# A change to a kernel

A Trainium2 kernel in raw Bass. Each change is traced through the code before it is run; then its result is given, and at the end why.

## The inputs

The reference program's inputs, by name, type and shape:

~~~text
x: float32 [6250, 128]
src: int32 [106250]
dst: int32 [106250]
edge_weight: float32 [106250]
L0_gnn_W1l: float32 [128, 128]
L0_gnn_b1l: float32 [128]
L0_gnn_W1r: float32 [128, 128]
L0_gnn_W2l: float32 [128, 128]
L0_gnn_b2l: float32 [128]
L0_gnn_W2r: float32 [128, 128]
L1_gnn_W_conv: float32 [128, 64]
L1_gnn_b_conv: float32 [64]
L1_gnn_W_lin: float32 [64, 128]
L1_gnn_b_lin: float32 [128]
L2_gnn_W1: float32 [128, 128]
L2_gnn_b1: float32 [128]
L2_gnn_W2: float32 [128, 128]
L2_gnn_b2: float32 [128]
L3_gnn_batch_ptr: int32 [11]
L3_gnn_W: float32 [3, 4, 128, 128]
L3_gnn_bias: float32 [3, 128]
L3_gnn_gamma: float32 [3, 128]
L3_gnn_beta: float32 [3, 128]
~~~

## The kernel

This version passes the check below. Parts that the changes do not touch are left out, as marked.

~~~python
import concourse.bass as bass
from concourse import mybir
from contextlib import ExitStack
import itertools
F32 = mybir.dt.float32
I32 = mybir.dt.int32
BF16 = mybir.dt.bfloat16
F32R = mybir.dt.float32r
ALU = mybir.AluOpType
ACT = mybir.ActivationFunctionType
P = 128
N, D, E = 6250, 128, 106250
D1 = 64
TILES = -(-N // P)
LAST = N - (TILES - 1) * P
CHUNKS = 832
STEPS = CHUNKS + TILES - 1
CG = 7
FULL = E // P
REST = E - FULL * P
NQ = 16
AHEAD = 32
RING = 64
SUB = 8
BATCH = 4
BODY = 16
GT = 7
GROUPS = TILES // GT
PAD_DST = 1 << 20
EPS = 1e-5
HOPS = 3
LAYERS = 3
LINKS = 16
STAGES = 5
assert RING >= AHEAD + 32 and RING >= NQ + TILES - 1 and STEPS % BODY == 0
assert CHUNKS % RING == 0 and TILES % GT == 0
CHP = 36
STP = CHP
MIX = 16
BIAS = 16
RB = 3
RS = 24
PB = 4
HB = 3
WIN = 64
LOWS = [min(max((15 * c - 56) >> 1, 0), 2 * P - WIN) for c in range(CHP)]
LEAD, TRAIL = 6, 8
GAP = 4
SLOTS = 6
UNIT = 4
ZQ = 2
NEAR = 40
WIDE = 680
WALK = 15
STG = 14
SOON = 3
assert STP % HB == 0 and RS % HB == 0 and 2 * MIX + 4 == CHP
KINDS = [0, 1, 2, 3, 4] + ["hop1", "hop2", "hop3"] * LAYERS
class Split:
# ... lines 60 to 69 left out
        order = [(-(-sum(dense[:k + 1]) * TILES * self.beats // self.mm) - 1, 0, self.ns + self.starts[k], w, k)
                 for k, w in enumerate(dense)]
        order += [(self.beat_of(sum(sparse[:q + 1]) // 2 * STP // HB - 1), 1, sum(sparse[:q]), w, q)
                  for q, w in enumerate(sparse)]
        self.order = sorted(order)
# ... lines 75 to 83 left out
    def place_of(self, m):
        k = sum(self.starts[i] * TILES <= m for i in range(1, len(self.dense)))
        return k, m - self.starts[k] * TILES
    def beat_of(self, batch):
        return self.lead + batch * (self.beats - self.lead - self.trail) // self.batches
    def batches_by(self, beat):
        return sum(self.beat_of(i) <= beat for i in range(self.batches))
    def batches_at(self, beat):
        return [i for i in range(self.batches) if self.beat_of(i) == beat]
    def groups_at(self, beats, beat):
        return [r for r in range(self.ng) if beats[r] == beat]
    def group(self, pair):
        q = 0
        while sum(self.sparse[:q + 1]) <= 2 * pair:
            q += 1
        return q
WHOLE = Split([], [4] * 11 + [3, 2])
LATE = Split([4, 4, 4, 4], [4] * 7 + [3, 2], 9, -2, last=2)
SPLITS = [WHOLE] * STAGES + [LATE] * (STG - STAGES)
CUTS = [0, 2, 7, 11, len(WHOLE.dense)]
NC = len(CUTS) - 1
AHEAD_OF_ROWS = 90
class Lanes:
    def __init__(self, chunk0, chunk1, lo, hi):
        self.edge0, self.lane, self.lo, self.hi = chunk0 * P, chunk1 - chunk0, lo, hi
        self.width = NEAR + self.lane + NEAR + 1
        assert NEAR < self.lane and (not chunk0 or self.lane <= self.edge0)
LISTS = [Lanes(chunk0, chunk1, 4 * CUTS[i] * P, min(4 * CUTS[i + 1] * P, N))
         for i, (chunk0, chunk1) in enumerate(((0, 143), (130, 483), (469, 755), (741, CHUNKS)))]
LISTS.append(Lanes(265, CHUNKS, LATE.ns * P, N))
LOADS = 6 * (NC - 1) + 10 + 2 * NC
MORE_LOADS = 15
FROM = [SPLITS[max(a - 1, 0)] for a in range(STG)]
GROUP0 = [sum(p.ng for p in SPLITS[:a]) for a in range(STG + 1)]
BATCH0 = [sum(p.batches for p in SPLITS[:a]) for a in range(STG + 1)]
PAIR0 = [sum(p.pairs for p in SPLITS[:a]) for a in range(STG + 1)]
BEAT0 = [sum(p.beats for p in SPLITS[:a]) for a in range(STG + 1)]
UNIT0 = [sum(len(SPLITS[i].dense) * FROM[i].ng for i in range(a)) for a in range(STG + 1)]
DENSE = [(a, k) for a in range(STG) for k in range(len(SPLITS[a].dense))]
SPARSE = [(a, q) for a in range(STG) for q in range(len(SPLITS[a].sparse))]
DENSE_AT = {g: i for i, g in enumerate(DENSE)}
SPARSE_AT = {g: i for i, g in enumerate(SPARSE)}
MOST = max(p.pairs for p in SPLITS)
NS = TILES - 1
RBLOCKS = -(-((TILES + 1) // 2) // RB)
WBLOCKS = -(-MOST // RB)
PAIRS = (TILES + 1) // 2
EDGES = E + 66 * P
BOUNDS = [(max(0, 17 * P * n - 1500) // (P * P), min((17 * P * n + 1500) // (P * P), CG - 1)) for n in range(1, TILES)]
SPAN = CHP - WALK
WB = SPAN // HB
assert SPAN % HB == 0 and PB * HB * (WIN + P) <= 2 * (SPAN - 7) * P and SPAN >= MIX + 3 and SPAN >= BODY
assert RS + PB * HB <= CHP
AHEAD_UNITS = 6
CONVERTED = 4
RAW = 4
PASSED = len(WHOLE.dense)
def by_vector(a, k, u):
    if a == 2:
        return u % 2 == 1
    if k == PASSED - 1:
        return False
    return u in ((9, 11) if k == 0 else (1, 3, 5, 7))
BY_VECTOR = [by_vector(a, k, u) for a in range(STAGES) for k in range(PASSED) for u in range(PASSED)]
VECTOR_BY = [0] + list(itertools.accumulate(BY_VECTOR))
SCALAR_BY = [n - v for n, v in enumerate(VECTOR_BY)]
SUMS, TURN, MIX, HIDE = 1, 3, 5, 5
def ending(n):
    return [divmod(n, PASSED * PASSED)[0:1] + (n // PASSED % PASSED,)] if 0 <= n < UNIT0[STAGES] and n % PASSED == PASSED - 1 else []
def pace(a, c):
    p = SPLITS[a]
    m = p.beat_of(c // HB) * p.mm // p.beats
    k, m = p.place_of(min(m, p.mm - 1))
    ends = itertools.accumulate(o[3] * p.dense[k] for o in FROM[a].order)
    return k * FROM[a].ng + sum(e <= m for e in ends) - AHEAD_UNITS
def turning(beat):
    return [(a, r) for a in range(STAGES, STG) if 0 <= beat - BEAT0[a] < 2 * SPLITS[a].beats
            for r in range(SPLITS[a].ng) if BEAT0[a] + SPLITS[a].turns[r] == beat]
def unit_turn(a, k, u):
    return UNIT0[a] + k * FROM[a].ng + u
def ln_turn(a, r):
    return sum(SPLITS[i].ng for i in (1, 2, 4, 7, 10) if i < a) + (r * 2 if a == STG - 1 else r)
def xo_turn(a, r):
    return sum(SPLITS[i].ng for i in (4, 7, 10) if i < a) + r
def turns_back(kind):
    return kind not in (3, 4, "hop3")
def turn_no(a, r):
    return sum(SPLITS[i].ng for i in range(a) if turns_back(KINDS[i])) + r
ROWS = ["L0_gnn_b1l", "L0_gnn_b2l", "L1_gnn_b_lin", "L2_gnn_b1", "L2_gnn_b2"]
SQUARE = ["L0_gnn_W1l", "L0_gnn_W1r", "L0_gnn_W2l", "L0_gnn_W2r"]
def program(nc, A, out):
    ctx = ExitStack()
    room_bytes, x_bytes, ring_bytes, hot_bytes = (SLOTS * UNIT * 256 + TILES * D) * 4, TILES * D * 4, CHP * D * 4, SPAN * P * 4
    x_at = nc.bump_sbuf(x_bytes + room_bytes + ring_bytes + hot_bytes)[0]
    room_at = x_at + x_bytes
    ring_at = room_at + room_bytes
    hot_at = ring_at + ring_bytes
    with ctx:
        def sb(name, shape, dt=F32):
            return ctx.enter_context(nc.sbuf_tensor(name, shape, dt))
        def pb(name, shape):
            return ctx.enter_context(nc.psum_tensor(name, shape, F32))
        def sem(name):
            return ctx.enter_context(nc.semaphore(name))
        tables = [nc.dram_tensor(f"table{i}", (TILES * P, D), F32, kind="Internal").ap() for i in range(2)]
        table = tables[0]
        dst_pad = nc.dram_tensor("dst_pad", (CG * P, P), F32, kind="Internal").ap()
        wgt_pad = nc.dram_tensor("wgt_pad", (CG * P, P), F32, kind="Internal").ap()
        src_pad = nc.dram_tensor("src_pad", (CG * P, P), F32, kind="Internal").ap()
        e_dst, e_src = (nc.dram_tensor(n, (EDGES,), I32, kind="Internal").ap() for n in ("e_dst", "e_src"))
        e_wgt = nc.dram_tensor("e_wgt", (EDGES,), F32, kind="Internal").ap()
        counts = nc.dram_tensor("counts", (len(WHOLE.dense) * P, TILES * 512), BF16, kind="Internal").ap()
        weights = nc.dram_tensor("weights", (len(LATE.dense) * P, TILES * 512), F32, kind="Internal").ap()
        x_kept = nc.dram_tensor("x_kept", (TILES, P, D), F32, kind="Internal").ap().rearrange("t p d -> p t d")
# ... lines 198 to 226 left out
        same = sb("same", [P, NC])
# ... lines 228 to 241 left out
        over = sb("over", [1, 2, NS])
        fits = sb("fits", [1, 5, PAIRS])
        fit = sb("fit", [1, 3])
        spare_i = sb("spare_i", [P, 3], I32)
        spare = sb("spare", [P, 2])
        off_f = sb("off_f", [P, 4, RBLOCKS])
        off_i = sb("off_i", [P, RBLOCKS], I32)
# ... lines 249 to 252 left out
        ring = rflat[:, 0:RING * D].rearrange("p (r d) -> p r d", d=D)
# ... lines 254 to 312 left out
        after = [3584 + 7 * sum(p.width for p in LISTS[:i]) for i in range(NC + 1)]
# ... lines 314 to 337 left out
        def names(text):
            return [sem(n) for n in text.split()]
# ... lines 340 to 352 left out
        zeroed_counts, zeroed_weights = ([sem(f"zeroed_{m}{i}") for i in range(ZQ)] for m in ("counts", "weights"))
# ... lines 354 to 369 left out
        DEG = STEPS
# ... lines 371 to 377 left out
            def step(self, a):
                return a * self.steps + (STEP0 + DEG)
            def added(self, a):
                return a * (self.steps + 1) + (ACC0 + DEG + 1)
            def built(self, a):
                return a * (self.steps // BATCH + 2) + (DEG // BATCH + 2)
        def ways(eng, name, fast_of, program_of):
            reg = eng.alloc_register(f"{name}_flag")
            eng.wait_ge(v_flag, 1)
            eng.load([reg], flag_i[0:1, 0:1])
            spread = eng.snap(reg, min_val=0, max_val=1)
            with eng.If(spread > 0):
                fast_of()
            with eng.Else():
                program_of(Way())
        def zero(eng, split, matrix_, zeroed, deep, begin, end):
            for i in range(begin, end):
                if i >= deep:
                    eng.wait_ge(zeroed[i % deep], i // deep * 16)
                g, h = divmod(i, 7)
                of = matrix_[min(g, len(split.dense) - 1) * P:(min(g, len(split.dense) - 1) + 1) * P, :]
                if split.dense[-1] > 1 or g < len(split.dense) - 1:
                    eng.dma_start(of[:, h * 3584:(h + 1) * 3584], zflat).then_inc(zeroed[i % deep], 16)
                else:
                    of = of.rearrange("p (b n) -> p b n", n=512)[:, h * 28:min(h * 28 + 28, TILES), 0:P]
                    eng.dma_start(of, zz[:, 0:min(28, TILES - h * 28), :]).then_inc(zeroed[i % deep], 16)
        def zero_short(eng, split, matrix_, zeroed, deep):
            for i in range(split.zeros_short):
                if i >= deep:
                    eng.wait_ge(zeroed[i % deep], i // deep * 16)
                g, h = divmod(i, 4)
                eng.dma_start(matrix_[g * P:(g + 1) * P, h * 6272:(h + 1) * 6272], zflat.bitcast(BF16)[:, 0:6272]
                              ).then_inc(zeroed[i % deep], 16)
        def wait_zeroed(eng, zeroed, deep, upto):
            for q in range(deep):
                eng.wait_ge(zeroed[q], (upto + deep - 1 - q) // deep * 16)
        def x_of(a):
            return hcur if a % 2 == 0 else acc
        def parts_of(a):
            return [x_high] if a == 2 else [x_high, x_low]
        def wait_converted(eng, n):
            if BY_VECTOR[n]:
                eng.wait_ge(vector_converted, VECTOR_BY[n + 1])
            else:
                eng.wait_ge(scalar_converted, SCALAR_BY[n + 1])
        def unit_columns(n):
            k, u = divmod(n % (PASSED * PASSED), PASSED)
            return WHOLE.dense[k] * WHOLE.dense[u] * P
        def tiles_v(a):
            return tables[a % 2].rearrange("(t p) d -> p t d", p=P)
        def stages(eng, way, stage_of):
            for a in range(STAGES):
                stage_of(way, a, a, None)
            with eng.Fori(0, LAYERS) as layer:
                for k in range(HOPS):
                    stage_of(way, layer * HOPS + (STAGES + k), "hop" + str(k + 1), layer)
        def scale_of(kind):
            return rcnt[:, :] if kind in (0, 1) else dinv[:, 0, :] if kind in (2, 3, 4) else dinv[:, 1, :]
        def uses_h(kind):
            return kind in (0, 1, "hop1")
# ... lines 438 to 442 left out
            def natural(nat, a):
                sp.dma_start(nat[:, 0:6, :], a[0:k6 * P].rearrange("(k p e) -> p k e", p=P, e=P)).then_inc(in_edges, 16)
                sp.dma_start(nat[0:FULL - k6, 6, :], a[k6 * P:FULL * P].rearrange("(p e) -> p e", e=P)).then_inc(in_edges, 16)
                sp.dma_start(nat[FULL - k6:FULL - k6 + 1, 6, 0:REST],
                             a[FULL * P:E].rearrange("(p e) -> p e", p=1)).then_inc(in_edges, 16)
# ... lines 448 to 480 left out
            def load_h():
                sp.dma_start(hcur[:, 0:TILES - 1, :],
                             A["x"][0:(TILES - 1) * P, :].rearrange("(t p) d -> p t d", p=P)).then_inc(in_h, 16)
                sp.dma_start(hcur[0:LAST, TILES - 1, :], A["x"][(TILES - 1) * P:N, :]).then_inc(in_h, 16)
# ... lines 485 to 563 left out
        def _(pool):
# ... lines 565 to 574 left out
            def scatter(which, i):
                m = (weights if which == NC else counts).rearrange("s (n a) -> (s n) a", a=1)
                pool.indirect_dma_start(
                    out=m, out_offset=bass.IndirectOffsetOnAxis(ap=lane_idx[which][:, i:i + 1], axis=0),
                    in_=lane_val[which][:, i:i + 1], in_offset=None).then_inc(scattered[which], 16)
# ... lines 580 to 587 left out
            for k, rows_, pad in blocks:
                n = min(RB * CHP, (PAIRS - 1 - k * RB) * CHP + MIX + 3)
                runs = pad.rearrange("(e a) -> e a", a=1)
                pool.indirect_dma_start(out=rows_[0:n, k, :], out_offset=None, in_=runs[:, :],
# ... lines 592 to 618 left out
            def whole(way):
                pool.wait_ge(scattered[0], AHEAD_OF_ROWS * 16)
                pool.wait_ge(pad_out, 48)
                pool.wait_ge(v_walk, 1)
                for k in range(CG):
                    for rows_, pad in ((dstep, dst_pad), (wstep, wgt_pad)):
                        pool.indirect_dma_start(out=rows_[:, k, :], out_offset=None, in_=pad[:, :],
                                                in_offset=bass.IndirectOffsetOnAxis(ap=chunk_idx[:, k:k + 1], axis=0)
                                                ).then_inc(walk_dma, 16)
                stages(pool, way, gather)
# ... lines 629 to 635 left out
                def lap(it, n):
                    for s in range(0, n, SUB):
                        pool.wait_ge(pe_step, way.step(a) + it * RING + (s + SUB - NQ))
                        if s % NQ == 0:
                            pool.wait_ge(idx_staged, a * (way.chunks // NQ) + it * (RING // NQ) + (s // NQ + 1))
                        pool.sem_inc(pool_go, 1)
                        for c in range(s, s + SUB):
                            pool.indirect_dma_start(out=ring[:, c, :], out_offset=None, in_=table[:, :],
                                                    in_offset=bass.IndirectOffsetOnAxis(ap=stage[:, c:c + 1], axis=0)
                                                    ).then_inc(landed[c % NQ], 16)
# ... lines 646 to 652 left out
        def _(act):
# ... lines 654 to 668 left out
            def root_degrees():
                act.wait_ge(v_steps, 2)
                act.activation(dtmp[:, :, :], dtmp[:, :, :], ACT.Sqrt).then_inc(a_deg, 1)
            def fast():
# ... lines 673 to 675 left out
                for n in range(1 - CONVERTED, UNIT0[STAGES] + 2 * PASSED):
                    if n + CONVERTED - 1 < UNIT0[STAGES] and not BY_VECTOR[n + CONVERTED - 1]:
                        converts(n + CONVERTED - 1)
                    for a, r in ending(n - 11):
                        if a == 1:
                            norm_turned_out(a, r)
                    for a, r in ending(n - 10):
                        if a == 2:
                            rooted(a, r)
                    for a, r in ending(n - 8):
                        if a == 1:
                            rooted(a, r)
                        if a == 4:
                            moved_out(a, r)
                    for a, r in ending(n - HIDE - 1):
                        if a == 2:
                            hidden_out(a, r)
                        if a == 4:
                            rooted(a, r)
                    for a, r in ending(n - TURN - 1):
                        if turns_back(KINDS[a]):
                            turned_out(a, r)
                    for a, r in ending(n - SUMS):
                        sums_out(a, r)
                for a in range(STAGES, STG):
# ... lines 701 to 717 left out
            def converts(n):
                act.wait_ge(raw_in[n % RAW], (n // RAW + 1) * 16)
                if n >= CONVERTED:
                    act.wait_ge(unit_used, n - CONVERTED + 1)
                cols = unit_columns(n)
                act.activation(converted[n % CONVERTED][:, 0:cols], raw[n % RAW][:, 0:cols], ACT.Copy).then_inc(scalar_converted, 1)
            def high_rows(a, batch):
                n = BATCH0[a] + batch
                (turn, slot), at = divmod(n * HB, RS), n % PB * HB
                if n >= PB:
                    act.wait_ge(batch_done, n - PB + 1)
                for i in range(HB):
                    act.wait_ge(chunk_in[slot + i], (turn + 1) * 16)
                    ins = act.activation(row_high[:, at + i, :], ring_f[:, slot + i, :], ACT.Copy,
                                         scale=f_wgt[:, batch * HB + i:batch * HB + i + 1])
                ins.then_inc(row_high_in, 1)
# ... lines 734 to 771 left out
            def hidden_out(a, r):
                w = SPLITS[a].order[r][3]
                act.wait_ge(f_h_ps, r + 1)
                act.activation(hT4[(GROUP0[a] + r) % 2][0:D1, 0:w, :].rearrange("p t d -> p (t d)"),
                               t_bank[1][0:D1, 0:w * P], ACT.Relu, bias=bc[:, :]).then_inc(f_h_done, 1)
            def rooted(a, r):
                w = SPLITS[a].order[r][3]
                act.wait_ge(f_var, ln_turn(a, r) + 1)
                act.activation(sd[:, 0:w], sd[:, 0:w], ACT.Sqrt).then_inc(f_sd, 1)
            def norm_turned_out(a, r):
                zT = zT4[(GROUP0[a] + r) % 2][:, 0:SPLITS[a].order[r][3], :].rearrange("p t d -> p (t d)")
                act.wait_ge(norm_ps, r + 1)
                act.activation(zT, t_bank[0][:, 0:SPLITS[a].order[r][3] * P], ACT.Copy).then_inc(norm_turned, 1)
# ... lines 785 to 808 left out
            def whole(way):
                root_degrees()
                stages(act, way, dense)
                with act.Fori(0, GROUPS) as g:
                    root(act, g + (3 + LAYERS) * GROUPS)
# ... lines 814 to 817 left out
                def quarter(a, it, q):
                    act.wait_ge(pe_step, way.step(a) + it * RING + ((q + 1) * NQ - RING))
                    act.sem_inc(act_go, 1)
                    act.activation(stage[:, q * NQ:(q + 1) * NQ], src_idx[:, bass.ds(it * RING + q * NQ, NQ)],
                                   ACT.Copy).then_inc(idx_staged, 1)
                def first_lap(a):
                    for q in range(RING // NQ):
                        quarter(a, 0, q)
# ... lines 826 to 835 left out
                def scaled(g):
                    for j in range(GT):
                        ins = act.activation(zin[:, j, :], acc[:, bass.ds(g * GT + j, 1), :], ACT.Copy,
                                             scale=scale[:, bass.ds(g * GT + j, 1)])
                    if uses_h(kind):
                        ins = act.activation(zin[:, GT:2 * GT, :], (xres if kind == 0 else hcur)[:, bass.ds(g * GT, GT), :],
                                             ACT.Copy)
                    ins.then_inc(z_ready, 1)
                def transposed(g):
                    act.wait_ge(zt_ps, a * GROUPS + g + 1)
                    act.sem_inc(act_go, 1)
                    for lo in range(0, n, 4):
                        hi = min(lo + 4, n)
                        last = act.activation(zT[:, lo:hi, :].rearrange("p t n -> p (t n)"),
                                              pT[:, lo * P:hi * P], ACT.Copy)
                    last.then_inc(zt_ready, 1)
                def hidden(g):
                    if kind == 2:
                        act.wait_ge(h64_ps, g + 1)
                        act.sem_inc(act_go, 1)
                        for lo, hi in ((0, 4), (4, 7)):
                            last = act.activation(zT[0:D1, GT + lo:GT + hi, :].rearrange("p t n -> p (t n)"),
                                                  pT[0:D1, lo * P:hi * P], ACT.Relu, bias=bc[:, :])
                        last.then_inc(h64_ready, 1)
                def norm(g):
                    first = {1: 0, 2: 1, 4: 2}.get(kind)
                    if first is not None:
                        root(act, first * GROUPS + g)
                    if kind == "hop3":
                        root(act, (layer + 3) * GROUPS + g)
# ... lines 866 to 881 left out
            def root(act, n):
                act.wait_ge(var_ready, n + 1)
                act.sem_inc(act_go, 1)
                act.activation(sd[:, :], sd[:, :], ACT.Sqrt).then_inc(sd_ready, 1)
            ways(act, "act", fast, whole)
        @block.tensor
        def _(pe):
# ... lines 889 to 902 left out
            def tables_and_degrees():
                pe.wait_ge(fast_rows, 2 * RBLOCKS * 16)
                pe.wait_ge(v_walk, 1)
                for k in range(RBLOCKS):
                    n = min(RB * CHP, (PAIRS - 1 - k * RB) * CHP + MIX + 3)
                    at = k // 4 * 512 + k % 4 * RB * CHP
                    pe.transpose(pwide[:, at:at + n], rows_df[0:n, k, :], ident[0:n, 0:n])
# ... lines 910 to 956 left out
            def step(way, a, it, j, gathers):
                if j % BATCH == 0:
                    pe.wait_ge(hot_ready, way.built(a) + it * (BODY // BATCH) + (j // BATCH + 1))
                    pe.wait_ge(acc_done, way.added(a) + it * BODY + (j - (BATCH - 1)))
                if gathers:
                    pe.wait_ge(landed[j % NQ], (a * (way.chunks // NQ) + it + j // NQ + 1) * 16)
                pe.sem_inc(pe_go, 1)
                slot = pe.snap(slots[j], min_val=0, max_val=RING - 1)
                pe.matmul(pstep[j // BATCH % 2][:, j % BATCH * D:(j % BATCH + 1) * D], hot[:, j, :],
                          ring[:, bass.ds(slot, 1), :], start=True, stop=True).then_inc(pe_step, 1)
            def load_slots(it):
                for q in range(0, BODY, 4):
                    pe.load(slots[q:q + 4], slot_row[0:1, bass.ds(it * (BODY) + q, 4)])
            def walk(way, a, gathers, lo, hi):
                with pe.Fori(lo, hi) as it:
                    load_slots(it)
                    for j in range(BODY):
                        step(way, a, it, j, gathers)
            def fast():
                tables_and_degrees()
                pe.wait_ge(parts_rdy, 1)
                for n in range(UNIT0[STAGES] + PASSED):
                    if n < UNIT0[STAGES]:
                        swept(n)
                    settled(n)
                for a in range(STAGES, STG):
                    p = SPLITS[a]
                    for b in range(p.beats):
                        for m in range(b * p.mm // p.beats, (b + 1) * p.mm // p.beats):
                            sweep(a, p, m)
                        posts(BEAT0[a] + b)
                        batches(BEAT0[a] + b)
                for b in range(LATE.turns[-1] - LATE.beats + 4):
                    posts(BEAT0[STG] + b)
                    batches(BEAT0[STG] + b)
            def swept(n):
                a, k, u = n // (PASSED * PASSED), n // PASSED % PASSED, n % PASSED
                w, first, nb = WHOLE.dense[k], WHOLE.order[u][2], WHOLE.order[u][3]
                at = DENSE_AT[a, k]
                bank, own = dense_bank[at % 2], KINDS[a] in (2, 3, 4)
                if u == 0 and at >= 2:
                    pe.wait_ge(z_done, at - 1)
                if k == 0 and a:
                    pe.wait_ge(x_rdy, GROUP0[a - 1] + u + 1)
                wait_converted(pe, n)
                for o in range(nb):
                    for i, part in enumerate(parts_of(a)):
                        last = u == PASSED - 1 and o == nb - 1 and i == len(parts_of(a)) - 1
                        ins = pe.matmul(bank[:, 0:w * P], part[:, first + o, :], converted[n % CONVERTED][:, o * w * P:(o + 1) * w * P],
                                        start=u == 0 and o == 0 and i == 0, stop=last and not own)
                if u == PASSED - 1 and own:
                    ins = selves(a, bank, WHOLE.starts[k], w)
                ins.then_inc(unit_used, 1)
            def settled(n):
                for a, r in ending(n - 12):
                    if a == 1:
                        narrowed(r)
                for a, r in ending(n - 10):
                    if a == 1:
                        normed(r)
                for a, r in ending(n - HIDE - 2):
                    if a == 2:
                        mixed(a, r)
                for a, r in ending(n - MIX):
                    if a in (0, 1):
                        mixed(a, r)
                    if a == 2:
                        hidden(a, r)
                for a, r in ending(n - TURN):
                    if turns_back(KINDS[a]):
                        turned(a, r)
                    else:
                        mixed(a, r)
            def batches(beat):
                for a in range(STAGES, STG):
                    p = SPLITS[a]
                    for batch in range(p.batches):
                        if BEAT0[a] + p.beat_of(batch) == beat:
                            for n in range(HB):
                                edges(a, p, batch, n)
            def normed(r):
                pe.wait_ge(norm_rdy, r + 1)
                for j in range(WHOLE.order[r][3]):
                    ins = pe.transpose(t_bank[0][:, j * P:(j + 1) * P], xres[:, WHOLE.order[r][2] + j, :], ident[:, :])
                ins.then_inc(norm_ps, 1)
            def narrowed(r):
                pe.wait_ge(norm_turned, r + 1)
                for j in range(WHOLE.order[r][3]):
                    ins = pe.matmul(t_bank[0][:, j * D1:(j + 1) * D1], zT4[(GROUP0[1] + r) % 2][:, j, :], wc[:, :],
                                    start=True, stop=True)
                ins.then_inc(narrow_ps, 1)
            def posts(beat):
                for g in turning(beat):
                    if turns_back(KINDS[g[0]]):
                        turned(*g)
                for g in turning(beat - 1):
                    mixed(*g)
            def sweep(a, p, m):
                k, done = p.place_of(m)
                w, at = p.dense[k], DENSE_AT[a, k]
                o, j = divmod(done, w)
                u = 0
                while o >= FROM[a].order[u][3]:
                    o -= FROM[a].order[u][3]
                    u += 1
                first, nb, n = FROM[a].order[u][2], FROM[a].order[u][3], unit_turn(a, k, u)
                slot = (n - UNIT0[STAGES]) % SLOTS
                bank = dense_bank[at % 2]
                begins, ends = done == 0, done == w * (TILES - 1)
                if begins and at >= 2:
                    b, kb = DENSE[at - 2]
# ... lines 1068 to 1078 left out
            def selves(a, bank, first, w):
                for i in range(w):
                    for k, part in enumerate(parts_of(a)):
                        ins = pe.matmul(bank[:, i * P:(i + 1) * P], part[:, first + i, :], ident_r[:, :], start=False,
                                        stop=i == w - 1 and k == len(parts_of(a)) - 1)
                return ins
# ... lines 1085 to 1122 left out
            def hidden(a, r):
                w = SPLITS[a].order[r][3]
                pe.wait_ge(f_zt_done, turn_no(a, r) + 1)
                for j in range(w):
                    ins = pe.transpose(t_bank[1][0:D1, j * P:(j + 1) * P], z4[:, j, 0:D1], ident[:, :])
                ins.then_inc(f_h_ps, 1)
            def mixed(a, r):
                G, w, kind = GROUP0[a] + r, SPLITS[a].order[r][3], KINDS[a]
                layer = (a - STAGES) // HOPS
                pe.wait_ge(z_done, G + 1)
                if uses_h(kind):
                    pe.wait_ge(f_zt_done, turn_no(a, r) + 1)
                if kind == 2:
                    pe.wait_ge(f_h_done, r + 1)
                if G >= 2:
                    pe.wait_ge(po_done, G - 1)
                for j in range(w):
                    o = o_bank[G % 2][:, j * P:(j + 1) * P]
                    z, h = zT4[G % 2][:, j, :], hT4[G % 2][:, j, :]
                    if kind in (0, 1):
                        pe.matmul(t_bank[1][:, j * P:(j + 1) * P], h, w0[:, 2 * kind + 1, :], start=True, stop=True)
                        ins = pe.matmul(o, z, w0[:, 2 * kind, :], start=True, stop=True)
                    elif kind == 2:
                        ins = pe.matmul(o, hT4[G % 2][0:D1, j, :], wlin[:, :], start=True, stop=True)
                    elif kind in (3, 4):
                        ins = pe.matmul(o, z, w2[:, kind - 3, :], start=True, stop=True)
                    else:
                        k, of = int(kind[3]), layer * (HOPS + 1)
                        if k == 1:
                            pe.matmul(t_bank[1][:, j * P:(j + 1) * P], h, w3[:, of, :], start=True, stop=True)
                        ins = pe.matmul(o, z, w3[:, of + k, :], start=True, stop=True)
                ins.then_inc(lin_done, 1)
# ... lines 1155 to 1174 left out
                    for j in range(GT):
                        o = pO[:, j * P:(j + 1) * P]
                        z, h = zT[:, j, :], zT[:, GT + j, :]
                        if kind in (0, 1):
                            last = pe.matmul(o, z, w0[:, 2 * kind, :], start=True, stop=False)
                            last = pe.matmul(o, h, w0[:, 2 * kind + 1, :], start=False, stop=True)
                        elif kind == 2:
                            last = pe.matmul(o, zT[0:D1, GT + j, :], wlin[:, :], start=True, stop=True)
                        elif kind in (3, 4):
                            last = pe.matmul(o, z, w2[:, kind - 3, :], start=True, stop=True)
                        else:
                            k = int(kind[3])
                            if k == 1:
                                pe.matmul(o, h, w3[:, bass.ds(layer * (HOPS + 1), 1), :], start=True, stop=False)
                            last = pe.matmul(o, z, w3[:, bass.ds(layer * (HOPS + 1) + k, 1), :],
                                             start=(k != 1), stop=True)
                    last.then_inc(o_ps, 1)
            def whole(way):
                general()
                stages(pe, way, dense)
            ways(pe, "pe", fast, whole)
        @block.vector
        def _(dve):
            V = nc.vector
            count = [0]
            def link(ins):
                count[0] += 1
                ins.then_inc(v_chain, 1)
                dve.wait_ge(v_chain, count[0])
            V.memset(xres[:, TILES - 1, :], 0.0)
            V.memset(hcur[:, TILES - 1, :], 0.0)
            V.memset(dnat_i, PAD_DST)
            V.memset(pad_i[:, :], PAD_DST)
            for i in range(NC):
                V.memset(lanes[i][1].bitcast(I32), PAD_DST)
                V.memset(lanes[i][4].bitcast(I32), 0)
            V.memset(zflat, 0.0).then_inc(v_nat, 1)
            V.memset(zero_col[:, :, :], 0.0)
            dve.wait_ge(g_const, 6)
            V.tensor_copy(iota[:, :], iota_i[:, :])
            V.tensor_copy(ident_r[:, :], ident[:, :])
            link(V.tensor_copy(number[:, :], ci[:, :]))
            link(V.tensor_copy(spare_i[:, 0:1], number[:, 0:1]))
            link(V.tensor_single_scalar(spare_i[:, 1:2], spare_i[:, 0:1], 3, ALU.arith_shift_right))
            link(V.tensor_single_scalar(spare_i[:, 2:3], spare_i[:, 0:1], 7, ALU.bitwise_and))
            link(V.tensor_copy(spare[:, :], spare_i[:, 1:3]))
            link(V.tensor_scalar(spare[:, 0:1], spare[:, 0:1], float(N), None, ALU.add))
            link(V.tensor_scalar(spare[:, 1:2], spare[:, 1:2], 96.0, None, ALU.mult))
            def summed(which):
                p, val = LISTS[which], lane_val[which][:, :]
                dst, eq, src, key, mask, lost = lanes[which][0:6]
                mid = slice(NEAR, NEAR + p.lane)
                link(V.tensor_copy(dst, eq.bitcast(I32)))
                link(V.tensor_copy(src, mask.bitcast(I32)))
                link(V.tensor_scalar(key, dst, dst[:, NEAR:NEAR + 1], None, ALU.subtract))
                if which < NC:
                    link(V.tensor_scalar(mask, dst, float(N), None, ALU.is_lt))
                    link(V.tensor_tensor(eq[:, mid], dst[:, mid], dst[:, 2 * NEAR + 1:], ALU.is_equal))
                    link(V.tensor_scalar(lost[:, mid], key[:, mid], float(WIDE), None, ALU.is_ge))
                    link(V.tensor_tensor(eq[:, mid], eq[:, mid], lost[:, mid], ALU.add))
                    link(V.tensor_tensor(eq[:, mid], eq[:, mid], mask[:, mid], ALU.mult))
                    V.reduce_sum(same[:, which:which + 1], eq[:, mid], axis=mybir.AxisListType.X).then_inc(v_same, 1)
                    dve.wait_ge(v_same, which + 1)
                    link(V.memset(val, 1.0))
                else:
                    wide = lanes[NC][6]
                    link(V.tensor_copy(val, wide[:, mid]))
                link(V.scalar_tensor_tensor(key, key, float(TILES * P), src, ALU.mult, ALU.add))
                link(V.memset(lost, 0.0))
                for k in range(1, NEAR + 1):
                    n = NEAR + p.lane
                    link(V.tensor_tensor(eq[:, 0:n], key[:, 0:n], key[:, k:k + n], ALU.is_equal))
                    add = eq
                    if which == NC:
                        add = mask
                        link(V.tensor_tensor(mask[:, mid], eq[:, mid], wide[:, NEAR + k:NEAR + k + p.lane], ALU.mult))
                    V.tensor_tensor(val, val, add[:, mid], ALU.add)
                    link(V.tensor_tensor(lost[:, mid], lost[:, mid], eq[:, NEAR - k:NEAR - k + p.lane], ALU.add))
            def place(which):
                p, val = LISTS[which], lane_val[which][:, :]
                l_dst, l_dst2, l_src, l_f0, l_f1, l_i5, l_i6 = (v[:, NEAR:NEAR + p.lane] for v in lanes[which][0:7])
                l_si, l_hi, l_di, l_lo = (v.bitcast(I32) for v in (l_dst, l_src, l_i5, l_i6))
                link(V.tensor_scalar(l_f0, l_dst, float(p.hi), None, ALU.is_lt))
                link(V.tensor_scalar(l_f1, l_dst, float(p.lo), None, ALU.is_ge))
                link(V.tensor_tensor(l_f0, l_f0, l_f1, ALU.mult))
                link(V.tensor_scalar(l_i5, l_i5, 0.5, None, ALU.is_lt))
                link(V.tensor_tensor(l_f0, l_f0, l_i5, ALU.mult))
                link(V.tensor_tensor(val, val, l_f0, ALU.mult))
                link(V.tensor_single_scalar(l_lo, step_i[:, 0:p.lane], 127, ALU.bitwise_and))
                link(V.tensor_copy(l_f1, l_lo))
                apart = float(CUTS[which] * 512) if which < NC else 0.0
                link(V.tensor_scalar(l_f1, l_f1, spare[:, 1:2], apart, ALU.add, ALU.add))
                link(V.tensor_scalar(l_dst, l_dst, float(-(LATE if which == NC else WHOLE).ns * P), None, ALU.add))
                if which >= NC - 1:
                    wider = float((LATE if which == NC else WHOLE).starts[-2] * P)
# ... lines 1270 to 1273 left out
                link(V.tensor_tensor(l_dst, l_dst, l_f1, ALU.add))
                link(V.tensor_scalar(l_src, l_src, spare[:, 0:1], None, ALU.subtract))
                link(V.tensor_tensor(l_src, l_src, l_f0, ALU.mult))
                link(V.tensor_scalar(l_src, l_src, spare[:, 0:1], None, ALU.add))
                link(V.tensor_copy(l_di, l_dst))
                link(V.tensor_copy(l_si, l_src))
# ... lines 1280 to 1332 left out
            link(V.tensor_scalar(fits[:, 2, 0:full], fits[:, 0, 0:full], float(WALK * P), None, ALU.is_ge))
            link(V.tensor_scalar(fits[:, 3, 0:full], fits[:, 0, 0:full], float((MIX + 3) * P), None, ALU.is_le))
            link(V.tensor_tensor(fits[:, 2, 0:full], fits[:, 2, 0:full], fits[:, 3, 0:full], ALU.mult))
            link(V.tensor_scalar(fits[:, 3, 0:full], fits[:, 1, 0:full], float(CHP * P), None, ALU.is_le))
            link(V.tensor_tensor(fits[:, 2, 0:full], fits[:, 2, 0:full], fits[:, 3, 0:full], ALU.mult))
            link(V.tensor_scalar(fits[:, 2, full:PAIRS], begun[0:1, NS:NS + 1], float(E - (MIX + 3) * P), None, ALU.is_ge))
            link(V.reduce_sum(fit[:, 2:3], fits[:, 2, :], axis=mybir.AxisListType.X))
            link(V.tensor_scalar(off_f[:, 0, 0:1], number[:, 0:1], float(CHP), None, ALU.is_ge))
# ... lines 1341 to 1406 left out
            def tables():
                dve.wait_ge(fast_rows, 2 * RBLOCKS * 16)
                last = MIX + 3
                dve.wait_ge(g_lows, CHP)
                V.tensor_copy(rows_df[0:RB * CHP, 0:RBLOCKS - 1, :], rows_d[0:RB * CHP, 0:RBLOCKS - 1, :].bitcast(I32))
# ... lines 1412 to 1420 left out
                for t in range(TILES):
                    p, side = divmod(t, 2)
                    k = p // RB
                    n = SPAN if t < TILES - 1 else MIX + 3
                    at = k // 4 * 512 + k % 4 * RB * CHP + p % RB * CHP + side * WALK
                    V.tensor_copy(walk_wgt[:, t * SPAN:t * SPAN + n], pwide[:, 1536 + at:1536 + at + n])
# ... lines 1427 to 1501 left out
            def build(it, j, weighted):
                i = it * BODY + j
                if weighted:
                    return V.tensor_scalar(hot[:, j % BODY, :], iota[:, :], dst_rel[:, bass.ds(i, 1)],
                                           wgt[:, bass.ds(i, 1)], ALU.is_equal, ALU.mult)
                return V.tensor_scalar(hot[:, j % BODY, :], iota[:, :], dst_rel[:, bass.ds(i, 1)], None, ALU.is_equal)
            def walk_start(weighted):
                for j in range(2 * BATCH):
                    ins = build(0, j, weighted)
                    if j % BATCH == BATCH - 1:
                        ins.then_inc(hot_ready, 1)
# ... lines 1513 to 1537 left out
                link(V.tensor_scalar(dinv[:, :, :], dmask[:, :, :], -1.0, 1.0, ALU.mult, ALU.add))
                link(V.tensor_tensor(dtmp[:, :, :], d2, dmask[:, :, :], ALU.mult))
                link(V.tensor_tensor(dtmp[:, :, :], dtmp[:, :, :], dinv[:, :, :], ALU.add))
                dve.sem_inc(v_steps, 2)
                dve.wait_ge(a_deg, 1)
                link(V.reciprocal(dinv[:, :, :], dtmp[:, :, :]))
                link(V.tensor_tensor(dinv[:, :, :], dinv[:, :, :], dmask[:, :, :], ALU.mult))
            def wide(col):
                return col.broadcast_to([P, GT, D])
            def column(x):
                return x.rearrange("p (t a) -> p t a", a=1)
            fast_count = [0]
            def then(ins):
                fast_count[0] += 1
                ins.then_inc(f_chain, 1)
                dve.wait_ge(f_chain, fast_count[0])
            def split_up(high, low, x):
                rest = rest_of[:, 0:x.shape[1], 0:x.shape[2]]
                then(V.tensor_single_scalar(rest.bitcast(I32), x.bitcast(I32), -4096, ALU.bitwise_and))
                V.tensor_copy(high, rest)
                return V.tensor_tensor(low, x, rest, ALU.subtract)
            def fast():
                tables()
                dve.wait_ge(in_x, 32)
                for _, _, first, w, _ in WHOLE.order:
                    sl = slice(first, first + w)
                    then(split_up(x_high[:, sl, :], x_low[:, sl, :], xres[:, sl, :]))
                degree_walk()
                dve.sem_inc(parts_rdy, 1)
                degrees()
                link(V.tensor_tensor(d2sq[:, :], dinv[:, 1, :], dinv[:, 1, :], ALU.mult))
                dve.sem_inc(fast_go, 1)
                V.memset(lanes[NC][1].bitcast(I32), PAD_DST)
                V.memset(lanes[NC][4].bitcast(I32), 0)
                V.memset(lanes[NC][6], 0.0).then_inc(lanes_free, 1)
                dve.wait_ge(lanes_in, 16 * (LOADS + MORE_LOADS))
                summed(NC)
                place(NC)
                for n in range(1 - CONVERTED, UNIT0[STAGES] + 2 * PASSED):
                    if n + CONVERTED - 1 < UNIT0[STAGES] and BY_VECTOR[n + CONVERTED - 1]:
                        converts(n + CONVERTED - 1)
                    for a, r in ending(n - 13):
                        if a == 1:
                            narrow_out(a, r)
                    for a, r in ending(n - HIDE - 3):
                        if a == 2:
                            post(a, r)
                    for a, r in ending(n - MIX - 1):
                        if a in (0, 1):
                            post(a, r)
                    for a, r in ending(n - TURN - 1):
                        if a in (3, 4):
                            post(a, r)
                    passing(n)
                dve.wait_ge(unit_used, UNIT0[STAGES])
                for a in range(STAGES, STG):
                    p = SPLITS[a]
                    for b in range(-SOON, p.turns[-1] + 2):
                        for batch in p.batches_at(b + SOON):
                            row_parts(a, batch)
                        for r in p.groups_at(p.turns, b - 1):
                            post(a, r)
            def converts(n):
                dve.wait_ge(raw_in[n % RAW], (n // RAW + 1) * 16)
                if n >= CONVERTED:
                    dve.wait_ge(unit_used, n - CONVERTED + 1)
                cols = unit_columns(n)
                V.tensor_copy(converted[n % CONVERTED][:, 0:cols], raw[n % RAW][:, 0:cols]).then_inc(vector_converted, 1)
            def passed_at(a, u):
                settles = {0: MIX + 1, 1: 13, 2: HIDE + 3, 3: TURN + 1}[a]
                return max(unit_turn(a, PASSED - 1, u) + 1, unit_turn(a, u, PASSED - 1) + settles)
            def passing(n):
                for a in range(STAGES - 1):
                    for u in range(PASSED):
                        if passed_at(a, u) == n:
                            passed_on(a, u)
            def passed_on(a, u):
                first, w = WHOLE.order[u][2], WHOLE.order[u][3]
                sl = slice(first, first + w)
                dve.wait_ge(unit_used, unit_turn(a, PASSED - 1, u) + 1)
                if a == 1:
                    ins = split_up(x_high[:, sl, 0:D1], x_high[:, sl, D1:D], acc[:, sl, 0:D1])
                else:
                    ins = split_up(x_high[:, sl, :], x_low[:, sl, :], acc[:, sl, :])
                ins.then_inc(x_rdy, 1)
                dve.wait_ge(x_rdy, GROUP0[a] + u + 1)
            def row_parts(a, batch):
                n, (pair, c) = BATCH0[a] + batch, divmod(batch * HB, CHP)
                slot, at = n * HB % RS, n % PB * HB
                rows_, high = ring_f[:, slot:slot + HB, :], row_high[:, at:at + HB, :]
                mid, low = row_mid[:, at:at + HB, :], row_low[:, at:at + HB, :]
                if n >= PB:
                    dve.wait_ge(batch_done, n - PB + 1)
                places = f_win[:, pair, c:c + HB].rearrange("p (s a) -> p s a", a=1).broadcast_to([P, HB, WIN])
                nodes = iota[:, 0:WIN].rearrange("p (a d) -> p a d", a=1).broadcast_to([P, HB, WIN])
                V.tensor_tensor(windows[:, at:at + HB, :], nodes, places, ALU.is_equal)
                dve.wait_ge(row_high_in, n + 1)
                for i in range(HB):
                    ins = V.scalar_tensor_tensor(rows_[:, i, :], rows_[:, i, :],
                                                 f_wgt[:, batch * HB + i:batch * HB + i + 1], high[:, i, :],
                                                 ALU.mult, ALU.subtract)
                then(ins)
                then(V.tensor_copy(mid, rows_))
                V.tensor_tensor(low, rows_, mid, ALU.subtract).then_inc(row_parts_in, 1)
            def post(a, r):
                kind, G = KINDS[a], GROUP0[a] + r
                first, w = SPLITS[a].order[r][2], SPLITS[a].order[r][3]
                layer = (a - STAGES) // HOPS
                sl = slice(first, first + w)
                xo, tt = xres[:, sl, :], t4[G % 2][:, 0:w, :]
                po = o_bank[G % 2][:, 0:w * P].rearrange("p (t d) -> p t d", d=D)
                if a >= STAGES - 1:
                    dve.wait_ge(x_rdy, min(G - 1, GROUP0[STG - 1]))
                if kind in (1, 2, 4, "hop2"):
                    row = rows3[:, 0, layer:layer + 1, :] if kind == "hop2" else rows[:, kind:kind + 1, :]
                    then(V.tensor_tensor(xo, xo, row.broadcast_to([P, w, D]), ALU.add))
                dve.wait_ge(lin_done, G + 1)
                rest = t_bank[1][:, 0:w * P].rearrange("p (t d) -> p t d", d=D)
                def scaled_sum(to, more):
                    for j in range(w):
                        ins = V.scalar_tensor_tensor(to[:, j, :], po[:, j, :], scale_of(kind)[:, first + j:first + j + 1],
                                                     more(j), ALU.mult, ALU.add)
                    return ins
# ... lines 1661 to 1734 left out
            def narrow_out(a, r):
                first, w = WHOLE.order[r][2], WHOLE.order[r][3]
                dve.wait_ge(narrow_ps, r + 1)
                for j in range(w):
                    ins = V.tensor_scalar(acc[:, first + j, 0:D1], t_bank[0][:, j * D1:(j + 1) * D1],
                                          dinv[:, 0, first + j:first + j + 1], None, ALU.mult)
                then(ins)
            def spread_of(tt, w, turn):
                for j in range(w):
                    ins = V.bn_stats(stats[:, j, :], tt[:, j, :])
                then(ins)
                for j in range(w):
                    ins = V.bn_aggr(mv[:, j, :], stats[:, j, :])
                then(ins)
                V.tensor_scalar(sd[:, 0:w], mv[:, 0:w, 1], EPS, None, ALU.add).then_inc(f_var, 1)
                dve.wait_ge(f_sd, turn + 1)
                then(V.reciprocal(rstd[:, 0:w], sd[:, 0:w]))
            def whole(way):
                count[0] = common
                general()
                stages(dve, way, dense)
                final()
            def dense(way, a, kind, layer):
# ... lines 1758 to 1773 left out
                def tile(g, j):
                    return bass.ds(g * GT + j, 1)
                def tiles_of(g):
                    return bass.ds(g * GT, GT)
                def passed_on(g):
                    for j in range(GT):
                        ins = V.tensor_scalar(ring[:, tile(g, j), :], acc[:, tile(g, j), :], scale[:, tile(g, j)],
                                              after[:, tile(g, j)], ALU.mult, ALU.mult)
                    ins.then_inc(tb_ready, 1)
                def finished(g):
                    G = a * GROUPS + g
                    links = [0]
                    def chained(ins):
                        links[0] += 1
                        ins.then_inc(v_group, 1)
                        dve.wait_ge(v_group, G * LINKS + links[0])
                        dve.sem_inc(dve_go, 1)
# ... lines 1791 to 1858 left out
            def moments(n, chained):
                for j in range(GT):
                    ins = V.bn_stats(stats[:, j, :], t[:, j, :])
                chained(ins)
                for j in range(GT):
                    ins = V.bn_aggr(mv[:, j, :], stats[:, j, :])
                chained(ins)
                chained(V.tensor_scalar(sd[:, :], mv[:, :, 1], EPS, None, ALU.add))
                dve.sem_inc(var_ready, 1)
                dve.wait_ge(sd_ready, n + 1)
                dve.sem_inc(dve_go, 1)
                chained(V.reciprocal(rstd[:, :], sd[:, :]))
            def normalise(n, chained, to):
                moments(n, chained)
                for j in range(GT):
                    ins = V.tensor_scalar(to(j), t[:, j, :], mv[:, j, 0:1], rstd[:, j:j + 1], ALU.subtract, ALU.mult)
                chained(ins)
            def final():
                total = STAGES + LAYERS * HOPS
                for g in range(GROUPS):
                    G = g + total * GROUPS
                    start = [0]
                    def chained(ins):
                        start[0] += 1
                        ins.then_inc(v_group, 1)
                        dve.wait_ge(v_group, G * LINKS + start[0])
# ... lines 1885 to 1891 left out
_INS = ["x", "src", "dst", "edge_weight", "L0_gnn_W1l", "L0_gnn_b1l", "L0_gnn_W1r", "L0_gnn_W2l", "L0_gnn_b2l",
        "L0_gnn_W2r", "L1_gnn_W_conv", "L1_gnn_b_conv", "L1_gnn_W_lin", "L1_gnn_b_lin", "L2_gnn_W1", "L2_gnn_b1",
        "L2_gnn_W2", "L2_gnn_b2", "L3_gnn_W", "L3_gnn_bias", "L3_gnn_gamma", "L3_gnn_beta"]
def kernel(**inputs):
# ... lines 1896 to 1900 left out
    for name in _INS:
        a = np.ascontiguousarray(inputs[name])
        arrays[f"in_{name}"] = a
        A[name] = nc.dram_tensor(f"in_{name}", a.shape, mybir.dt.from_np(a.dtype), kind="ExternalInput").ap()
    out = nc.dram_tensor("out", (N, D), F32, kind="ExternalOutput").ap()
# ... lines 1906 to 1909 left out
~~~

## The check

Each version is built for the chip and then run in the instruction-level simulator with its race detector on. The run must end, and the outputs must be finite and agree with the reference within bounds. A version can fail by a data race, a semaphore race, a deadlock, NaN or inf, wrong values, a read of memory that it has not written, or a refusal by the build. The simulator fills memory that was never written with NaN and refuses most reads of bytes that still belong to an earlier tile. The race detector takes semaphore waits and drains, with what follows from them, as order. Queue order serves between TensorE's matmuls and transposes, except in the row-tile case below; on another engine it does not order a compute instruction's write after an earlier compute instruction's read, whatever the distance. It also counts as data races, when nothing orders them, two engines on one PSUM bank and 32-partition quadrant, reads included; two matmuls from different row tiles of one tiling mode into one bank and quadrant; and two Pool instructions in which different Q7 cores both read or both write the same 16 partitions, the cores being counted from each operand's start partition. A wait on an engine's compute instruction covers its earlier compute instructions. Most reads of SBUF or PSUM bytes last written under another tensor's name are refused, padding included.

## Change 1, to the kernel above

~~~diff
--- before.py
+++ after.py
@@ -147,7 +147,7 @@
 BY_VECTOR = [by_vector(a, k, u) for a in range(STAGES) for k in range(PASSED) for u in range(PASSED)]
 VECTOR_BY = [0] + list(itertools.accumulate(BY_VECTOR))
 SCALAR_BY = [n - v for n, v in enumerate(VECTOR_BY)]
-SUMS, TURN, MIX, HIDE = 1, 3, 5, 5
+SUMS, TURN, MIXED, HIDE = 1, 3, 5, 5
 def ending(n):
     return [divmod(n, PASSED * PASSED)[0:1] + (n // PASSED % PASSED,)] if 0 <= n < UNIT0[STAGES] and n % PASSED == PASSED - 1 else []
 def pace(a, c):
@@ -1017,7 +1017,7 @@
                 for a, r in ending(n - HIDE - 2):
                     if a == 2:
                         mixed(a, r)
-                for a, r in ending(n - MIX):
+                for a, r in ending(n - MIXED):
                     if a in (0, 1):
                         mixed(a, r)
                     if a == 2:
@@ -1582,7 +1582,7 @@
                     for a, r in ending(n - HIDE - 3):
                         if a == 2:
                             post(a, r)
-                    for a, r in ending(n - MIX - 1):
+                    for a, r in ending(n - MIXED - 1):
                         if a in (0, 1):
                             post(a, r)
                     for a, r in ending(n - TURN - 1):
@@ -1604,7 +1604,7 @@
                 cols = unit_columns(n)
                 V.tensor_copy(converted[n % CONVERTED][:, 0:cols], raw[n % RAW][:, 0:cols]).then_inc(vector_converted, 1)
             def passed_at(a, u):
-                settles = {0: MIX + 1, 1: 13, 2: HIDE + 3, 3: TURN + 1}[a]
+                settles = {0: MIXED + 1, 1: 13, 2: HIDE + 3, 3: TURN + 1}[a]
                 return max(unit_turn(a, PASSED - 1, u) + 1, unit_turn(a, u, PASSED - 1) + settles)
             def passing(n):
                 for a in range(STAGES - 1):
~~~

### Trace

1. Hunks.
- Hunk 1: the module-level unpack binds `MIXED` instead of `MIX`. It touches every later read of `MIX`.
- Hunk 2: PE `settled` reads `ending(n - MIXED)`, which places `mixed` for a in (0, 1) and `hidden` for a == 2.
- Hunk 3: DVE `fast` reads `ending(n - MIXED - 1)`, which places `post`.
- Hunk 4: `passed_at` uses `MIXED + 1` for stage 0.

2. Value of `MIX` before and after. `MIX = 16` stands near the top, and the old unpack rebound it to 5. Asserts such as `2 * MIX + 4 == CHP` (36) ran while it was 16, but function bodies run later and saw 5. They now see 16. Hunks 2 to 4 keep 5, so those offsets do not move. The real change is in the fit test and the row tables.

3. Fit test. Before: `fits[:, 2]` needed at least `WALK * P` = 1920, and `fits[:, 3]` at most `(MIX + 3) * P` = 1024. No count meets both, so the pair fit was always 0. Now the upper bound is 19*128 = 2432. With 106250 edges over 6250 nodes, a full tile averages 17*128 = 2176, inside 1920..2432. A pair averages 4352, below 36*128 = 4608. The last tile has 106 nodes, about 1802 edges, so it begins near 104448, above E - 2432 = 103818. Ordinary inputs now fit, and `ways` should take `fast_of()` where it took the general way. The fast path must therefore be traced.

4. Does the larger reach overrun? PAIRS = 25, RBLOCKS = 9. For k = 0, n = min(108, 883) = 108. For k = 7, n = min(108, 127) = 108. For k = 8, n = 19. Pool gathers with this expression and PE transposes `rows_df[0:n, k, :]` with the same one. For t = 48, `tables` reads n = 19 columns at `at` = 1024, which the k = 8 transpose of 19 rows wrote. For t = 47, p = 23, k = 7: p % 3 * 36 + 15 + 21 = 108, exactly the block. The assert `SPAN >= MIX + 3` gives 21 >= 19. Widths agree. The conversion of the last block is partly left out.

5. Can the conversions and sweeps deadlock? `converts(n)` waits `unit_used` >= n - 3, and runs three iterations ahead. At n = 4 it needs unit 0 swept, whose own conversion came at loop index -3. At n = 350, `swept(350)` needs converted 350, made at index 347. UNIT0[5] = 845; the last conversion, 844, falls at index 841 and waits for 841 units. It closes by `if n >= CONVERTED`.

6. Does stage 0 to 1 pass on in time? The last ending is n = 168: `mixed` at 173, `post` at 174, `passed_on(0, 12)` at 174. PE needs it at unit 169 + 12 = 181. For u = 0, passing is at max(157, 12 + 6) = 157 and use is at 169. Both closed by `max(...)` in `passed_at`.

7. Tightest place, stage 1 to 2. Ending 337: `normed` 347, `norm_turned_out` 348, `narrowed` 349, `narrow_out` 350, `passed_on` 350, and `swept(350)` waits for it. PE issues `narrowed` at iteration 349, before that wait. DVE runs `narrow_out` before `passing(n)`. No cycle.

8. Does root wait on a blocked engine? For a = 2, `post` sits at ending + 8 and waits `f_sd`; ACT answers at ending + 10 and first converts unit ending + 13, needing PE through ending + 9. DVE has already converted through ending + 11, so PE gets there. For a = 1 (post +6, rooted +8) and a = 4 (+4, +6) the slack is the same. Closed.

9. Buffers in those stages. `converted` has four slots; slot reuse follows `unit_used`, an engine completion. `zT4` read by `narrowed` (ending + 12) is next written two groups on, after sums of a later dense block from PE. `narrowed` overwrites `t_bank[0]` only after `norm_turned`, the ACT read's completion. The turned bodies are left out. In `split_up`, `then` closes the write to `rest`, and `passed_on` ends on `x_rdy` before `rest` is rewritten.

10. PE row tiles: `mixed` for kind 2 uses 64 rows, `hT4[G % 2][0:D1, j, :]`, always from partition 0. Two different row tiles of that mode do not appear in `o_bank`. The transpose in `hidden` has 128 input rows and 64 output partitions. Closed.

11. Weighing. The edit is more than a rename: it opens the fast path. The riskiest newly effective access is the last block's 19-column read of `pwide`, closed by the matching `MIX + 3` in gather, transpose and copy. The pass schedule keeps its 5 and shows no cycle. Left-out parts of the fast path hold the remaining risk, most likely a race. A pass is the forecast.

Verdict before the run: it passes the check (chance of passing: 68 in 100).

### Result

The version failed with a data race.

~~~text
RaceCondition: Single-core race (core 0)
WRITE(counts) without proper synchronization with prior op WRITE(counts) that updates scattered0 to 1552, but this WRITE only waited on scattered0 >= 1440. Both are SDMA packets (numbered per (queue, engine) ring, over the whole run, in the order their producers registered them): prior is packet #117 on SWDGE queue 0 (qPoolDynamic) engine 14; current is packet #149 on SWDGE queue 0 (qPoolDynamic) engine 14: same ring (engine 14), but no packet from #117 up to (not including) #149 carries DMB or WB, and a bit on the later packet itself orders nothing before it. Remedy: DMB or WB on the earlier  [cut]
Prior Instruction I-4748 :  PL DMACopy out=[dt.bfloat16@counts_set:[[1, 41746432], [1, 1]]] in=[dt.bfloat16@lane_val0_set+96:[[143, 128], [1, 1]], dt.int32@lane_idx0_set+96:[[143, 128], [1, 1]], R[Pool_last_index_4746]] queue=qPoolDynamic mode=Copy oob_is_err=True cce_op=AluOpType.bypass single_packet=False ant_dge_precooked=False  update:S[scattered0]+=16
Current Instruction I-4844 :  PL DMACopy out=[dt.bfloat16@counts_set:[[1, 41746432], [1, 1]]] in=[dt.bfloat16@lane_val0_set+128:[[143, 128], [1, 1]], dt.int32@lane_idx0_set+128:[[143, 128], [1, 1]], R[Pool_last_index_4842]] queue=qPoolDynamic mode=Copy oob_is_err=True cce_op=AluOpType.bypass single_packet=False ant_dge_precooked=False  update:S[scattered0]+=16
~~~

## Trying a fix

The message names two scatters of list 0: column 96 raises `scattered0` to 97*16 = 1552, column 128 has waited only for 90*16 = 1440, the `AHEAD_OF_ROWS` count. Dropped edges go to row `N + (p >> 3)`, column `96*(p & 7) + (i & 127)`. Column 96 of one partition gives 96r + 96; column 128 of the next gives 96(r+1) + 0, the same element. Hunk 1 set this off: with `MIX` 16 the fit test passes and the fast way, likely the one issuing columns past 90, runs. Lists wider than 128 also repeat spare places. The repair needs disjoint places within 128 columns, hence a stride of 128, whose last column 1023 still fits two 512-column groups, and completion of earlier columns before each wrap, supplied in `scatter` for every list.

~~~diff
--- before.py
+++ after.py
@@ -574,4 +574,6 @@
                 pool.memset(lows[:, :, c:c + 1], float(LOWS[c])).then_inc(g_lows, 1)
             def scatter(which, i):
+                if i and i % 128 == 0:
+                    pool.wait_ge(scattered[which], i * 16)
                 m = (weights if which == NC else counts).rearrange("s (n a) -> (s n) a", a=1)
                 pool.indirect_dma_start(
@@ -1220,5 +1222,5 @@
             link(V.tensor_copy(spare[:, :], spare_i[:, 1:3]))
             link(V.tensor_scalar(spare[:, 0:1], spare[:, 0:1], float(N), None, ALU.add))
-            link(V.tensor_scalar(spare[:, 1:2], spare[:, 1:2], 96.0, None, ALU.mult))
+            link(V.tensor_scalar(spare[:, 1:2], spare[:, 1:2], 128.0, None, ALU.mult))
             def summed(which):
                 p, val = LISTS[which], lane_val[which][:, :]
~~~

Inside 128 columns every partition now has its own spare places, and the wait for `i * 16` covers every earlier column before a place comes round again. It counts all increments issued so far, so no later one can fill it, provided columns are issued in ascending order. Each list spans at least two groups, so column 1023 stays in its own groups. The remaining risk is a second fault in the newly opened fast way, much of which is left out. Chance of passing: 72 in 100.

The patched version passed the check.

The pass confirms that the stride of 128 together with the new wait removes the reported race; it was not run on a chip. The stride cures the shared cell. "The repair needs" is too strong for the wait: in list 0, columns 128 to 142 meet only 0 to 14, which the 1440 wait covers. In wider lists it may repeat left-out order. Ascending issue was assumed. The claim that column 1023 stays in the groups of each list was also not shown by printed code alone: the last list holds groups of 3 and 2 tiles, and the lines that place columns there are left out. It gives up overlap between scatters at each wrap.

## Why change 1 failed

The rule that decides the case is the message's: two writes on one ring, with no barrier between them and no wait that covers the first, are not ordered. The DMA page of the Trainium skill agrees.

Before the change the general way was taken, likely without the scatters from column 90 on, whose loop is not printed. Columns 0 to 89 alone share no spare place, because they stay below the stride of 96.

In a shared spare cell both writes carry zero, by `V.tensor_tensor(val, val, l_f0, ALU.mult)`, into source rows from `N` on, where no live edge points. On a chip the order would likely not matter; not run.

The trace in hindsight. Step 3 rightly found that the fast path opens, but the trace then followed only the row tables, the five-stage schedule with its buffers, and the PE row tiles. No step visited `scatter` or `place`. Step 11 took the `pwide` read for the riskiest newly effective access and put the remaining risk on unseen parts.

The printed code gave the overlap: a stride of `96.0` against a mask of 127, so that neighbouring lanes share 32 offsets, and 143 columns in list 0, so that the offset wraps. `scatter` held no wait, and the one printed mark, `pool.wait_ge(scattered[0], AHEAD_OF_ROWS * 16)` in `whole`, covers columns 0 to 89 only. The message reports the matching 1440 on the fast way too. That called for a race suspicion.

The counts in steps 3 to 8 recount correctly. The trace named no second fault, and the patched version showed none.

To carry over. When a rename restores a constant and opens a path that was never taken, compute the destination addresses of that path's scatters, dead lanes included. Compare the stride between lanes with the span of the masked column, then see which pairs the completion waits cover.
